# A change to a kernel

A Trainium2 kernel in Tile for eight cores. Each change is traced through the code before it is run; then its result is given, and at the end why.

## The inputs

From the reference program:

~~~python
kernel_name = 'mk_prb_d1_jaxref_r8_5e9536'
~~~

The reference program's inputs, by name, type and shape, before any split over the cores:

~~~text
L0_attn_x: bfloat16 [8, 512, 256]
L0_attn_W_cq: bfloat16 [256, 128]
L0_attn_q_scale: bfloat16 [128]
L0_attn_W_dq_nope: bfloat16 [128, 2048]
L0_attn_W_dq_rope: bfloat16 [128, 1024]
L0_attn_W_ckv: bfloat16 [256, 64]
L0_attn_kv_scale: bfloat16 [64]
L0_attn_W_dk_nope: bfloat16 [64, 2048]
L0_attn_W_dv: bfloat16 [64, 2048]
L0_attn_W_krope: bfloat16 [256, 64]
L0_attn_W_o: bfloat16 [2048, 256]
L0_ffn_gate_w: bfloat16 [256, 32]
L0_ffn_wg: bfloat16 [32, 256, 96]
L0_ffn_wu: bfloat16 [32, 256, 96]
L0_ffn_wd: bfloat16 [32, 96, 256]
L0_ffn_sg: bfloat16 [256, 192]
L0_ffn_su: bfloat16 [256, 192]
L0_ffn_sd: bfloat16 [192, 256]
~~~

## The kernel

This version passes the check below. Lines that stand in the diff are not repeated here, as marked.

~~~python
# ... lines 1 to 3 stand in the diff
import concourse.tile as tile
from concourse import mybir
BF = mybir.dt.bfloat16
F32 = mybir.dt.float32
AF = mybir.ActivationFunctionType
OP = mybir.AluOpType
AX = mybir.AxisListType
S, D, NH, NE, FE = 512, 256, 16, 32, 96
NB = 4
ISQ = float(1.0 / np.sqrt(192.0))
C = 160
NC9 = C // 16
GROUPS = [(3 * i, min(3, NE - 3 * i)) for i in range(11)]
def input_shard_spec():
    a = ("core_a", "core_b", "hbm")
    return {
        "L0_attn_x": (a, None, None),
        "L0_attn_W_dq_nope": (None, a),
        "L0_attn_W_dk_nope": (None, a),
        "L0_attn_W_dv": (None, a),
        "L0_attn_W_o": (a, None),
    }
def _consts():
    i = np.arange(32)
    inv = 1.0 / 10000.0 ** (i * 2.0 / 64)
    ang = np.arange(S)[:, None] * inv[None, :]
    c, s = np.cos(ang), np.sin(ang)
    cT = np.tile(c.T, (4, 1))
    sT = np.tile(s.T, (4, 1))
    sgn = np.where((np.arange(128) // 32) % 2 == 0, -1.0, 1.0)[:, None]
    rope_q = np.stack([cT, sT * sgn], 1)
    ck = c.reshape(NB, 128, 32).transpose(1, 0, 2) / NH
    sk = s.reshape(NB, 128, 32).transpose(1, 0, 2) / NH
    rope_k = np.concatenate([ck, sk], 2)
# ... lines 38 to 49 stand in the diff
    base = (e // 4) * 640 + e % 4
# ... lines 51 to 70 stand in the diff
    with (
        tc.sbuf_pool(name="w", bufs=1) as wp,
        tc.sbuf_pool(name="a", bufs=1) as ap,
        tc.sbuf_pool(name="t", bufs=3) as tp,
        tc.sbuf_pool(name="u", bufs=2) as up,
# ... lines 76 to 134 stand in the diff
        mv = ap.tile([128, NB, 2], F32, name="mv")
        for b in range(NB):
            nc.vector.bn_stats(st[:, b], x[:, b])
            nc.vector.bn_aggr(mv[:, b], st[:, b])
        rstd = ap.tile([128, NB], F32, name="rstd")
        nc.vector.tensor_scalar(rstd[:], mv[:, :, 1], 1e-5, None, OP.add)
        nc.gpsimd.tensor_tensor(rstd[:], rstd[:], mhalf[:, 0:4], OP.pow)
        nmr = ap.tile([128, NB], F32, name="nmr")
        nc.vector.scalar_tensor_tensor(nmr[:], mv[:, :, 0], -1.0, rstd[:], OP.mult, OP.mult)
        xn = ap.tile([128, NB, D], BF, name="xn")
        for b in range(NB):
            nc.vector.tensor_scalar(xn[:, b], x[:, b], rstd[:, b:b + 1], nmr[:, b:b + 1], OP.mult, OP.add)
        ones = wp.tile([128, 128], BF, name="ones")
        nc.gpsimd.memset(ones[:], 1.0)
        xT = ov.tile([128, 2, S], BF, name="xT", offset=18432)
        for k in range(2):
            pt = pm.tile([128, S], BF, name="pt", tag="m", bufs=2)
            for b in range(NB):
                nc.tensor.transpose(pt[:, b * 128:(b + 1) * 128], x[:, b, k::2], ident)
            nc.scalar.copy(xT[:, k], pt[:])
        lg = pm.tile([128, NB, NE], F32, name="lg", tag="m", bufs=2)
# ... lines 156 to 162 stand in the diff
        nc.vector.tensor_copy(gs[:], gsp[:])
        lgt = ap.tile([128, NB, NE], F32, name="lgt")
        lgu = ap.tile([128, NB, NE], F32, name="lgu")
        bc = lambda v: v.unsqueeze(2).to_broadcast([128, NB, NE])
        nc.vector.tensor_tensor(lgu[:], gs[:].unsqueeze(1).to_broadcast([128, NB, NE]), bc(nmr[:]), OP.mult)
        nc.vector.tensor_tensor(lgt[:], lg[:], bc(rstd[:]), OP.mult)
# ... lines 169 to 224 stand in the diff
        i8 = ap.tile([128, NB, 8], U32, name="i8")
        for b in range(NB):
            nc.vector.max_index(i8[:, b], m8[:, b], sc[:, b])
        ej = ap.tile([128, 24], F32, name="ej")
        nc.vector.tensor_copy(ej[:].rearrange("p (b j) -> p b j", b=NB), i8[:, :, 0:6])
        oh = ap.tile([128, 24, NE], F32, name="oh")
        nc.vector.tensor_tensor(oh[:], io[:, 0:32].unsqueeze(1).to_broadcast([128, 24, 32]), ej[:].unsqueeze(2).to_broadcast([128, 24, 32]), OP.is_equal)
        rg = lambda a: io[:, a:a + 32].unsqueeze(1).to_broadcast([128, NB, NE])
        G1 = ap.tile([128, NB, NE], F32, name="G1")
        G2 = ap.tile([128, NB, NE], F32, name="G2")
        nc.vector.scalar_tensor_tensor(G1[:], pos[:], 127.5, rg(68), OP.is_ge, OP.mult)
        nc.vector.scalar_tensor_tensor(G2[:], pos[:], 5.0, rg(36), OP.mult, OP.add)
        nc.vector.tensor_tensor(G1[:], G1[:], G2[:], OP.add)
        for b in range(NB):
            nc.vector.tensor_tensor(oh[:, b * 6:b * 6 + 6], oh[:, b * 6:b * 6 + 6], G1[:, b].unsqueeze(1).to_broadcast([128, 6, NE]), OP.mult)
        psl = ap.tile([128, 24], F32, name="psl")
# ... lines 241 to 334 stand in the diff
            for b in range(NB):
                nc.tensor.transpose(pt[:, b * 128:(b + 1) * 128], src[:, b], ident)
            nc.vector.tensor_scalar(dst[:], pt[:], scale[:], None, OP.mult)
        nqT = ap.tile([128, S], BF, name="nqT")
        tr4(nq, nqT, qsc)
        keyA = ap.tile([128, S], BF, name="keyA")
        tr4(ktA, keyA, ksA)
        keyB = ap.tile([128, S], BF, name="keyB")
# ... lines 343 to 365 stand in the diff
            pu = pgp.tile([FE, S], F32, name="pu", tag="g")
            for w_, pp in ((gw_, pg), (uw_, pu)):
                for q in range(n):
                    for k in range(2):
                        nc.tensor.matmul(pp[:, q * cols:(q + 1) * cols], lhsT=w_(q, k), rhs=rhs(q, k), start=(k == 0), stop=(k == 1))
            nn = n * cols
            th = tp.tile([FE, S], BF, name="th")
            nc.scalar.activation(th[:, 0:nn], pg[:, 0:nn], AF.Tanh, scale=0.5)
            t2 = tp.tile([FE, S], BF, name="t2")
            nc.vector.scalar_tensor_tensor(t2[:, 0:nn], th[:, 0:nn], 1.0, pg[:, 0:nn], OP.add, OP.mult)
            nc.vector.scalar_tensor_tensor(act, t2[:, 0:nn], 0.5, pu[:, 0:nn], OP.mult, OP.mult)
        for e0, n in GROUPS:
            act = tp.tile([FE, 3 * C], BF, name="act")
            ffn(n, lambda q, k: wg[:, e0 + q, k], lambda q, k: wu[:, e0 + q, k],
                lambda q, k: xg[:, (e0 + q) * C:(e0 + q + 1) * C, k], C, act[:, 0:n * C])
            for q in range(n):
                e = e0 + q
# ... lines 383 to 396 stand in the diff
        for c in range(2):
            act = ap.tile([FE, S], BF, name=f"acts{c}")
# ... lines 399 to 404 stand in the diff
            s3 = ps.tile([128, 2, 256], F32, name="s3", tag="s")
            for hh in range(2):
                h = 2 * p + hh
                key = keys[hh]
                s1 = ps.tile([128, S], F32, name="s1", tag="s")
                nc.tensor.matmul(s1[:], lhsT=key[:, 0:128], rhs=qT[:, h], start=True, stop=True)
                nc.scalar.activation(P[:, hh * 1024:hh * 1024 + 512], s1[:], AF.Exp, scale=ISQ)
                s2 = ps.tile([128, S], F32, name="s2", tag="s")
                nc.tensor.matmul(s2[:, 0:384], lhsT=key[:, 128:256], rhs=qT[:, h, 128:512], start=True, stop=True)
                nc.tensor.matmul(s2[:, 384:512], lhsT=key[:, 384:512], rhs=qT[:, h, 384:512], start=True, stop=True)
                nc.scalar.activation(P[:, hh * 1024 + 512:hh * 1024 + 1024], s2[:], AF.Exp, scale=ISQ)
                nc.tensor.matmul(s3[:, hh], lhsT=key[:, 256:384], rhs=qT[:, h, 256:512], start=True, stop=True)
            nc.scalar.activation(P[:, 2048:2560], s3[:].rearrange("p a b -> p (a b)"), AF.Exp, scale=ISQ)
            d1 = P[:, 0:2048].rearrange("p (a b) -> p a b", b=512)[:, :, 0:128]
# ... lines 419 to 428 stand in the diff
                    elif j == 1:
                        o = hh * 1024 + 512 + (i - 1) * 128
                    elif j == 3:
                        o = hh * 1024 + 896
                    else:
                        o = 2048 + hh * 256 + (i - 2) * 128
                    return P[:, o:o + 128]
                for i in range(NB):
                    for j in range(i + 1):
                        nc.tensor.matmul(pv[:, i], lhsT=blk(j, i), rhs=va[:, j], start=(j == 0), stop=(j == i))
                rc = tp.tile([128, NB], F32, name="rc")
                nc.vector.reciprocal(rc[:], pv[:, :, 64])
                nc.vector.tensor_tensor(cn[:, :, hh], pv[:, :, 0:64], rc[:].unsqueeze(2).to_broadcast([128, NB, 64]), OP.mult)
            pt = pm.tile([128, S], BF, name="pt", tag="m", bufs=2)
            for b in range(NB):
                nc.tensor.transpose(pt[:, b * 128:(b + 1) * 128], cn[:, b].rearrange("p a b -> p (a b)"), ident)
            nc.vector.tensor_copy(ctxT[:, p], pt[:])
        ysel = ov.tile([128, 24, D], BF, name="ysel", offset=0)
        for c in range(24):
            nc.gpsimd.indirect_dma_start(out=ysel[:, c], out_offset=None, in_=yd[:].rearrange("g r d -> (g r) d"),
# ... lines 449 to 454 stand in the diff
                nc.tensor.matmul(acc[:], lhsT=ctxT[:, p, b * 128:(b + 1) * 128], rhs=AB[:, p, 128:384], start=(p == 0), stop=False)
            for c in range(2):
                nc.tensor.matmul(acc[:], lhsT=acts[c][:, b * 128:(b + 1) * 128], rhs=wsd[:, c], start=False, stop=False)
            for j in range(6):
# ... lines 459 to 466 stand in the diff
~~~

## The check

Each version is built for the chip and then run in the instruction-level simulator with its race detector on. The run must end, and the outputs must be finite and agree with the reference within bounds. A version can fail by a data race, a semaphore race, a deadlock, NaN or inf, wrong values, a read of memory that it has not written, or a refusal by the build. The simulator fills memory that was never written with NaN and refuses most reads of bytes that still belong to an earlier tile. Tile gives a tile its slot at its first write; tiles of one tag take their slots in the order in which the code first writes them, while other ready work may be reordered; a deadlock over slots is found when the kernel is built. The race detector takes semaphore waits and drains, with what follows from them, as order. Queue order serves between TensorE's matmuls and transposes, except in the row-tile case below; on another engine it does not order a compute instruction's write after an earlier compute instruction's read, whatever the distance. It also counts as data races, when nothing orders them, two engines on one PSUM bank and 32-partition quadrant, reads included; two matmuls from different row tiles of one tiling mode into one bank and quadrant; and two Pool instructions in which different Q7 cores both read or both write the same 16 partitions, the cores being counted from each operand's start partition. A wait on an engine's compute instruction covers its earlier compute instructions. Most reads of SBUF or PSUM bytes last written under another tensor's name are refused, padding included.

## Change 1, to the kernel above

~~~diff
--- before.py
+++ after.py
@@ -1,3 +1,4 @@
+from contextlib import ExitStack
 import numpy as np
 import ml_dtypes
 import concourse.bass as bass
@@ -38,12 +39,15 @@
     t = np.arange(128)
     ident = np.eye(128)
     upper = (t[:, None] < t[None, :]).astype(np.float64)
-    cb = np.concatenate([ident, upper], 1)
-    fold = (t[:, None] % 16 == t[None, :] % 16).astype(np.float64)
-    diag = np.zeros((128, 8, NC9))
+    causal = (t[None, :] >= t[:, None]).astype(np.float64)
+    cb = np.concatenate([ident, upper, causal], 1)
+    fold = (t[:, None] // 8 == t[None, :] % 16).astype(np.float64)
+    diag = np.zeros((128, NC9, 8))
     for p in range(128):
-        diag[p, p // 16, :] = 1
+        diag[p, :, p % 8] = 1
     diag = np.tile(diag.reshape(128, -1), (1, 4))
+    ci = np.concatenate([np.repeat(np.arange(16), 8), np.repeat(np.arange(NC9) - 256, 8)])
+    ci = np.tile(ci, (128, 1))
     tok2 = 2.0 * (np.arange(NB)[None, :] * 128 + t[:, None])
     ch = np.concatenate([fold, diag], 1)
     e = np.arange(32)
@@ -51,20 +55,22 @@
     over = 159 * (e % 4) - 636
     row = lambda v: np.tile(v, (128, 1))
     io = np.concatenate([row(e), tok2, row(base), row(over)], 1)
-    return rope_q, rope_k, cb, ch, io
+    return rope_q, rope_k, cb, ch, io, ci
 def kernel(tc, ins, outs):
     nc = tc.nc
     F16 = mybir.dt.float16
     I32 = mybir.dt.int32
+    I16 = mybir.dt.int16
     U16 = mybir.dt.uint16
     U32 = mybir.dt.uint32
-    rope_q_np, rope_k_np, cb_np, ch_np, io_np = _consts()
+    rope_q_np, rope_k_np, cb_np, ch_np, io_np, ci_np = _consts()
     b16 = lambda a: np.ascontiguousarray(a.astype(ml_dtypes.bfloat16))
     f32 = lambda a: np.ascontiguousarray(a.astype(np.float32))
     rope_q_d = nc.inline_tensor(b16(rope_q_np.reshape(128, -1)), "c_ropeq")
     rope_k_d = nc.inline_tensor(f32(rope_k_np.reshape(128, -1)), "c_ropek")
     cb_d = nc.inline_tensor(b16(cb_np), "c_cb")
     ch_d = nc.inline_tensor(np.ascontiguousarray(ch_np.astype(np.float16)), "c_ch")
+    ci_d = nc.inline_tensor(np.ascontiguousarray(ci_np.astype(np.int16)), "c_ci")
     io_d = nc.inline_tensor(f32(io_np), "c_io")
     I = {k.replace("L0_attn_", "").replace("L0_ffn_", ""): v for k, v in ins.items()}
     out = outs[0]
@@ -76,59 +82,62 @@
         tc.sbuf_pool(name="ov", bufs=1) as ov,
         tc.sbuf_pool(name="ov2", bufs=1) as ov2,
         tc.psum_pool(name="pm", bufs=1) as pm,
-        tc.psum_pool(name="ps", bufs=2) as ps,
-        tc.psum_pool(name="po", bufs=1) as po,
-        tc.psum_pool(name="pg", bufs=1) as pgp,
+        tc.psum_pool(name="ps", bufs=3) as ps,
+        tc.psum_pool(name="pg", bufs=3) as pgp,
         tc.tile_pool(name="dr", bufs=1, space=bass.MemoryType.DRAM) as dr,
+        ExitStack() as ctx,
     ):
         x = ap.tile([128, NB, D], BF, name="x")
         nc.sync.dma_start(x[:], I["x"][0].rearrange("(b p) d -> p b d", p=128))
-        cb = wp.tile([128, 256], BF, name="cb")
+        cb = wp.tile([128, 384], BF, name="cb")
         nc.scalar.dma_start(cb[:], cb_d[:])
-        ident, upper = cb[:, 0:128], cb[:, 128:256]
+        ident, upper, causal = cb[:, 0:128], cb[:, 128:256], cb[:, 256:384]
         gw = wp.tile([128, 2, NE], BF, name="gw")
         nc.sync.dma_start(gw[:], I["gate_w"][:, :].rearrange("(p k) n -> p k n", k=2))
+        wall = wp.tile([128, 2, 256], BF, name="wall")
+        nc.scalar.dma_start(wall[:, :, 0:128], I["W_cq"][:, :].rearrange("(p k) n -> p k n", k=2))
+        nc.sync.dma_start(wall[:, :, 128:192], I["W_ckv"][:, :].rearrange("(p k) n -> p k n", k=2))
+        nc.scalar.dma_start(wall[:, :, 192:256], I["W_krope"][:, :].rearrange("(p k) n -> p k n", k=2))
+        ci = wp.tile([128, 128 + 8 * NC9], I16, name="ci")
+        nc.sync.dma_start(ci[:], ci_d[:])
         wqn = wp.tile([128, 256], BF, name="wqn")
-        nc.scalar.dma_start(wqn[:], I["W_dq_nope"][:, :])
+        nc.sync.dma_start(wqn[:], I["W_dq_nope"][:, :])
         wkv = wp.tile([64, 2, 256], BF, name="wkv")
         nc.sync.dma_start(wkv[:, 0], I["W_dk_nope"][:, :])
-        nc.scalar.dma_start(wkv[:, 1], I["W_dv"][:, :])
+        nc.sync.dma_start(wkv[:, 1], I["W_dv"][:, :])
         wo = wp.tile([128, 2, D], BF, name="wo")
         nc.sync.dma_start(wo[:], I["W_o"][:, :].rearrange("(h p) d -> p h d", p=128))
         kv16 = wp.tile([128, 1], BF, name="kv16")
-        nc.scalar.dma_start(kv16[0:64, :], I["kv_scale"][:].rearrange("(p o) -> p o", o=1))
+        nc.sync.dma_start(kv16[0:64, :], I["kv_scale"][:].rearrange("(p o) -> p o", o=1))
         nc.sync.dma_start(kv16[64:128, :], I["kv_scale"][:].rearrange("(p o) -> p o", o=1))
         io = wp.tile([128, 100], F32, name="io")
         nc.sync.dma_start(io[:], io_d[:])
         ch = wp.tile([128, 128 + 32 * NC9], F16, name="ch")
         nc.sync.dma_start(ch[:], ch_d[:])
         fold, diag = ch[:, 0:128], ch[:, 128:128 + 32 * NC9]
-        wall = wp.tile([128, 2, 256], BF, name="wall")
-        nc.scalar.dma_start(wall[:, :, 0:128], I["W_cq"][:, :].rearrange("(p k) n -> p k n", k=2))
-        nc.sync.dma_start(wall[:, :, 128:192], I["W_ckv"][:, :].rearrange("(p k) n -> p k n", k=2))
-        nc.sync.dma_start(wall[:, :, 192:256], I["W_krope"][:, :].rearrange("(p k) n -> p k n", k=2))
+        ropek = wp.tile([128, NB, 64], F32, name="ropek")
+        nc.sync.dma_start(ropek[:], rope_k_d[:].rearrange("p (b f) -> p b f", b=NB))
         qs16 = wp.tile([128, 1], BF, name="qs16")
         nc.sync.dma_start(qs16[:], I["q_scale"][:].rearrange("(p o) -> p o", o=1))
-        ropek = wp.tile([128, NB, 64], F32, name="ropek")
-        nc.sync.dma_start(ropek[:], rope_k_d[:].rearrange("p (b f) -> p b f", b=NB))
-        wqr = wp.tile([128, 1024], BF, name="wqr")
-        nc.sync.dma_start(wqr[:], I["W_dq_rope"][:, :])
-        ropeq = wp.tile([128, 2, S], BF, name="ropeq")
-        nc.sync.dma_start(ropeq[:], rope_q_d[:].rearrange("p (b f) -> p b f", b=2))
         wg = wp.tile([128, NE, 2, FE], BF, name="wg")
         wu = wp.tile([128, NE, 2, FE], BF, name="wu")
         wd = wp.tile([FE, NE, D], BF, name="wd")
+        wqr = wp.tile([128, 1024], BF, name="wqr")
+        ropeq = wp.tile([128, 2, S], BF, name="ropeq")
         wsg = wp.tile([128, 2, 192], BF, name="wsg")
-        nc.sync.dma_start(wsg[:], I["sg"][:, :].rearrange("(p k) f -> p k f", k=2))
         wsu = wp.tile([128, 2, 192], BF, name="wsu")
-        nc.sync.dma_start(wsu[:], I["su"][:, :].rearrange("(p k) f -> p k f", k=2))
         wsd = wp.tile([FE, 2, D], BF, name="wsd")
-        nc.sync.dma_start(wsd[:], I["sd"][:, :].rearrange("(c f) d -> f c d", f=FE))
         for c in range(4):
             sl = slice(c * 8, c * 8 + 8)
             nc.sync.dma_start(wg[:, sl], I["wg"][sl].rearrange("e (p k) f -> p e k f", k=2))
             nc.sync.dma_start(wu[:, sl], I["wu"][sl].rearrange("e (p k) f -> p e k f", k=2))
             nc.sync.dma_start(wd[:, sl], I["wd"][sl].rearrange("e f d -> f e d"))
+            if c == 0:
+                nc.sync.dma_start(wqr[:], I["W_dq_rope"][:, :])
+                nc.sync.dma_start(ropeq[:], rope_q_d[:].rearrange("p (b f) -> p b f", b=2))
+        nc.sync.dma_start(wsg[:], I["sg"][:, :].rearrange("(p k) f -> p k f", k=2))
+        nc.sync.dma_start(wsu[:], I["su"][:, :].rearrange("(p k) f -> p k f", k=2))
+        nc.sync.dma_start(wsd[:], I["sd"][:, :].rearrange("(c f) d -> f c d", f=FE))
         mhalf = wp.tile([128, 8], F32, name="mhalf")
         nc.gpsimd.memset(mhalf[:], -0.5)
         st = ap.tile([128, NB, 6], F32, name="st")
@@ -156,7 +165,7 @@
         for b in range(NB):
             for k in range(2):
                 nc.tensor.matmul(lg[:, b], lhsT=xT[:, k, b * 128:(b + 1) * 128], rhs=gw[:, k], start=(k == 0), stop=(k == 1))
-        gsp = po.tile([128, NE], F32, name="gsp", tag="o")
+        gsp = pgp.tile([128, NE], F32, name="gsp", tag="g")
         for k in range(2):
             nc.tensor.matmul(gsp[:], lhsT=ones[:], rhs=gw[:, k], start=(k == 0), stop=(k == 1))
         gs = ap.tile([128, NE], F32, name="gs")
@@ -169,56 +178,96 @@
         nc.vector.tensor_tensor(lgt[:], lgt[:], lgu[:], OP.add)
         sc = ap.tile([128, NB, NE], F32, name="sc")
         nc.scalar.activation(sc[:], lgt[:], AF.Exp, scale=-1.0)
-        nc.vector.tensor_scalar(sc[:], sc[:], 1.0, None, OP.add)
-        nc.vector.reciprocal(sc[:], sc[:])
+        nc.vector.tensor_scalar(sc[:], sc[:], -1.0, -1.0, OP.mult, OP.add)
         m8 = ap.tile([128, NB, 8], F32, name="m8")
         scr = ap.tile([128, NB, NE], F32, name="scr")
         for b in range(NB):
             nc.vector.max(m8[:, b], sc[:, b])
-        nc.vector.memset(m8[:, :, 6:8], -1.0)
-        for b in range(NB):
-            nc.vector.match_replace(scr[:, b], m8[:, b], sc[:, b], -4.0)
+        nc.vector.memset(m8[:, :, 6:8], 2.0)
+        for b in range(NB):
+            nc.vector.match_replace(scr[:, b], m8[:, b], sc[:, b], 1.0)
         maskb = ap.tile([128, NB, NE], BF, name="maskb")
-        nc.vector.tensor_scalar(maskb[:], scr[:], -2.0, None, OP.is_lt)
-        pos = po.tile([128, NB, NE], F32, name="pos", tag="o")
+        nc.vector.tensor_scalar(maskb[:], scr[:], 0.0, None, OP.is_ge)
+        pos = pgp.tile([128, NB, NE], F32, name="pos", tag="g")
         for b in range(NB):
             for bb in range(b + 1):
                 nc.tensor.matmul(pos[:, b], lhsT=(upper if bb == b else ones[:]), rhs=maskb[:, bb], start=(bb == 0), stop=(bb == b))
-        posm = ap.tile([128, NB, NE], F32, name="posm")
-        nc.vector.scalar_tensor_tensor(posm[:], maskb[:], -4096.0, pos[:], OP.mult, OP.add)
         posi = ap.tile([128, NB, NE], I32, name="posi")
-        nc.vector.tensor_scalar(posi[:], posm[:], 4096.0, None, OP.add)
-        hi = ap.tile([128, NB, NE], I32, name="hi")
-        nc.vector.tensor_scalar(hi[:], posi[:], 4, None, OP.arith_shift_right)
-        lo = ap.tile([128, NB, NE], I32, name="lo")
-        nc.vector.tensor_scalar(lo[:], posi[:], 15, None, OP.bitwise_and)
-        oa = ov2.tile([128, NB * NE, 16], F16, name="oa", offset=0)
-        nc.vector.tensor_tensor(oa[:], lo[:].rearrange("p b e -> p (b e)").unsqueeze(2).to_broadcast([128, NB * NE, 16]),
-                                io[:, 0:16].unsqueeze(1).to_broadcast([128, NB * NE, 16]), OP.is_equal)
-        obm = ov2.tile([128, NB * NE, NC9], F16, name="obm", offset=4096)
-        nc.vector.tensor_tensor(obm[:], hi[:].rearrange("p b e -> p (b e)").unsqueeze(2).to_broadcast([128, NB * NE, NC9]),
-                                io[:, 0:NC9].unsqueeze(1).to_broadcast([128, NB * NE, NC9]), OP.is_equal)
-        for b in range(NB):
-            o = obm[:, b * NE:(b + 1) * NE].rearrange("p e c -> p (e c)")
+        nc.vector.scalar_tensor_tensor(posi[:], maskb[:], -4096.0, pos[:], OP.mult, OP.add)
+        hi = ap.tile([128, NB * 4, 8], I16, name="hi")
+        nc.vector.tensor_scalar(hi[:], posi[:].rearrange("p b (g e) -> p (b g) e", e=8), 4, None, OP.arith_shift_right)
+        lo = ap.tile([128, NB * 4, 8], I16, name="lo")
+        nc.vector.tensor_scalar(lo[:], posi[:].rearrange("p b (g e) -> p (b g) e", e=8), 15, None, OP.bitwise_and)
+        bi = lambda v, n: v.rearrange("p (c e) -> p c e", e=8).unsqueeze(1).to_broadcast([128, 16, n, 8])
+        obm = ov2.tile([128, NB * 4, NC9, 8], F16, name="obm", offset=4096)
+        nc.vector.tensor_tensor(obm[:], hi[:].unsqueeze(2).to_broadcast([128, 16, NC9, 8]), bi(ci[:, 128:128 + 8 * NC9], NC9), OP.is_equal)
+        for b in range(NB):
+            o = obm[:, b * 4:(b + 1) * 4].rearrange("p g c e -> p (g c e)")
             nc.vector.tensor_scalar(o, o, io[:, 32 + b:33 + b], None, OP.mult)
-        idp = po.tile([128, 4, 8 * NC9], F32, name="idp", tag="o")
+        oa = ov2.tile([128, NB * 4, 16, 8], F16, name="oa", offset=0)
+        nc.vector.tensor_tensor(oa[:], lo[:].unsqueeze(2).to_broadcast([128, 16, 16, 8]), bi(ci[:, 0:128], 16), OP.is_equal)
+        idp = pgp.tile([128, 4, 8 * NC9], F32, name="idp", tag="g")
         for g in range(4):
             for b in range(NB):
-                q = b * NE + g * 8
-                nc.tensor.matmul(idp[:, g], lhsT=oa[:, q:q + 8].rearrange("p e c -> p (e c)"),
-                                 rhs=obm[:, q:q + 8].rearrange("p e c -> p (e c)"), start=(b == 0), stop=(b == NB - 1))
+                q = b * 4 + g
+                nc.tensor.matmul(idp[:, g], lhsT=oa[:, q].rearrange("p c e -> p (c e)"),
+                                 rhs=obm[:, q].rearrange("p c e -> p (c e)"), start=(b == 0), stop=(b == NB - 1))
         idm = ap.tile([128, 32 * NC9], F16, name="idm")
         nc.vector.tensor_tensor(idm[:], idp[:].rearrange("p g c -> p (g c)"), diag, OP.mult)
-        idf = po.tile([128, 32 * NC9], F32, name="idf", tag="o")
+        idf = pgp.tile([128, 32 * NC9], F32, name="idf", tag="g")
         nc.tensor.matmul(idf[:], lhsT=fold, rhs=idm[:], start=True, stop=True)
         idg = ap.tile([128, 32 * NC9], U16, name="idg")
-        nc.vector.tensor_copy(idg[:], idf[:])
+        nc.vector.tensor_copy(idg[:].rearrange("p (g e c) -> p g e c", g=4, e=8), idf[:].rearrange("p (g c e) -> p g e c", g=4, e=8))
         xnT2 = ap.tile([128, S, 2], BF, name="xnT2")
         for k in range(2):
             pt = pm.tile([128, S], BF, name="pt", tag="m", bufs=2)
             for b in range(NB):
                 nc.tensor.transpose(pt[:, b * 128:(b + 1) * 128], xn[:, b, k::2], ident)
             nc.scalar.copy(xnT2[:, :, k], pt[:])
+        kvs2 = wp.tile([128, 1], F32, name="kvs2")
+        nc.gpsimd.tensor_copy(kvs2[:], kv16[:])
+        ptq = pm.tile([128, 2, 128], BF, name="ptq", tag="m", bufs=2)
+        for q in range(2):
+            nc.tensor.transpose(ptq[:, q], wqn[:, q * 128:(q + 1) * 128], ident)
+        wqT = wp.tile([128, 2, 128], BF, name="wqT")
+        nc.scalar.copy(wqT[:], ptq[:])
+        ptk = pm.tile([128, 2, 2, 64], BF, name="ptk", tag="m", bufs=2)
+        for s_ in range(2):
+            for q in range(2):
+                nc.tensor.transpose(ptk[:, s_, q], wkv[:, s_, q * 128:(q + 1) * 128], cb[0:64, 0:64])
+        wkvT = wp.tile([128, 2, 2, 64], BF, name="wkvT")
+        nc.scalar.copy(wkvT[:], ptk[:])
+        ab = wp.tile([128, 384], BF, name="ab")
+        pa = pm.tile([128, 2, 64], F32, name="pa", tag="m", bufs=2)
+        for q in range(2):
+            nc.tensor.matmul(pa[:, 1 - q], lhsT=wqT[:, q], rhs=wkvT[:, 0, q], start=True, stop=True)
+        nc.scalar.copy(ab[:, 0:128], pa[:].rearrange("p a b -> p (a b)"))
+        pb = pm.tile([128, D], F32, name="pb", tag="m", bufs=2)
+        for q in range(2):
+            nc.tensor.matmul(pb[q * 64:q * 64 + 64, :], lhsT=wkvT[:, 1, q], rhs=wo[:, q], start=True, stop=True)
+        nc.scalar.activation(ab[:, 128:384], pb[:], AF.Copy, scale=kvs2[:])
+        AB = wp.tile([128, 8, 384], BF, name="AB")
+        RG = [list(range(8))]
+        with tc.collective(replica_groups=RG, shared_outs=[AB[:]], sems=1) as cc:
+            (recv,) = cc.sems
+            cc.remote_dma_broadcast_einops(AB[:], ab[:], remote_sem=recv, repeat="R p f -> S p R f")
+            cc.wait_inc(recv, 16, acquire=[AB[:]])
+        ss = ap.tile([128, 2, NB], F32, name="ss")
+        junk = ap.tile([128, 128], F32, name="junk")
+        pps = []
+        for hb in range(2):
+            pp = ps.tile([128, 2, 256], F32, name="pp", tag="s")
+            for q in range(2):
+                b = hb * 2 + q
+                for k in range(2):
+                    nc.tensor.matmul(pp[:, q], lhsT=xnT2[:, b * 128:(b + 1) * 128, k], rhs=wall[:, k], start=(k == 0), stop=(k == 1))
+                nc.scalar.activation(junk[:], pp[:, q, 0:128], AF.Square, accum_out=ss[:, 0, b:b + 1])
+                nc.scalar.activation(junk[:, 0:64], pp[:, q, 128:192], AF.Square, accum_out=ss[:, 1, b:b + 1])
+            pps.append(pp)
+        nc.vector.tensor_scalar(ss[:, 0], ss[:, 0], 1.0 / 128, 1e-6, OP.mult, OP.add)
+        nc.vector.tensor_scalar(ss[:, 1], ss[:, 1], 1.0 / 64, 1e-6, OP.mult, OP.add)
+        rs = ap.tile([128, 2, NB], F32, name="rs")
+        nc.gpsimd.tensor_tensor(rs[:], ss[:], mhalf[:].rearrange("p (a b) -> p a b", a=2), OP.pow)
         xg = ov.tile([128, NE * C, 2], BF, name="xg", offset=0)
         for e0, n in GROUPS:
             nc.gpsimd.indirect_copy(xg[:, e0 * C:(e0 + n) * C], xnT2[:], idg[:, e0 * NC9:(e0 + n) * NC9], True)
@@ -241,94 +290,43 @@
         nc.vector.tensor_reduce(psl[:], oh[:], AX.X, OP.add)
         idc = ap.tile([128, 24], I32, name="idc")
         nc.vector.tensor_scalar(idc[:], psl[:], float(NE * C - 1), None, OP.min)
+        r6 = ap.tile([128, NB, 6], F32, name="r6")
+        nc.vector.reciprocal(r6[:], m8[:, :, 0:6])
         wsum = ap.tile([128, NB], F32, name="wsum")
-        nc.vector.tensor_reduce(wsum[:], m8[:, :, 0:6], AX.X, OP.add)
-        nc.vector.tensor_scalar(wsum[:], wsum[:], 1e-20, None, OP.add)
+        nc.vector.tensor_reduce(wsum[:], r6[:], AX.X, OP.add)
+        nc.vector.tensor_scalar(wsum[:], wsum[:], -1e-20, None, OP.add)
         nc.vector.reciprocal(wsum[:], wsum[:])
-        w6 = ap.tile([128, NB, 6], BF, name="w6")
-        nc.vector.tensor_tensor(w6[:], m8[:, :, 0:6], wsum[:].unsqueeze(2).to_broadcast([128, NB, 6]), OP.mult)
-        dg = ap.tile([128, 24, 128], BF, name="dg")
-        nc.vector.tensor_tensor(dg[:], ident.unsqueeze(1).to_broadcast([128, 24, 128]),
-                                w6[:].rearrange("p b j -> p (b j)").unsqueeze(2).to_broadcast([128, 24, 128]), OP.mult)
-        kvs2 = wp.tile([128, 1], F32, name="kvs2")
-        nc.vector.tensor_copy(kvs2[:], kv16[:])
-        ptq = pm.tile([128, 2, 128], BF, name="ptq", tag="m", bufs=2)
-        for q in range(2):
-            nc.tensor.transpose(ptq[:, q], wqn[:, q * 128:(q + 1) * 128], ident)
-        wqT = wp.tile([128, 2, 128], BF, name="wqT")
-        nc.vector.tensor_copy(wqT[:], ptq[:])
-        ptk = pm.tile([128, 2, 2, 64], BF, name="ptk", tag="m", bufs=2)
-        for s_ in range(2):
-            for q in range(2):
-                nc.tensor.transpose(ptk[:, s_, q], wkv[:, s_, q * 128:(q + 1) * 128], cb[0:64, 0:64])
-        wkvT = wp.tile([128, 2, 2, 64], BF, name="wkvT")
-        nc.vector.tensor_copy(wkvT[:], ptk[:])
-        ab = wp.tile([128, 384], BF, name="ab")
-        pa = pm.tile([128, 2, 64], F32, name="pa", tag="m", bufs=2)
-        for q in range(2):
-            nc.tensor.matmul(pa[:, 1 - q], lhsT=wqT[:, q], rhs=wkvT[:, 0, q], start=True, stop=True)
-        nc.vector.tensor_copy(ab[:, 0:128], pa[:].rearrange("p a b -> p (a b)"))
-        pb = pm.tile([128, D], F32, name="pb", tag="m", bufs=2)
-        for q in range(2):
-            nc.tensor.matmul(pb[q * 64:q * 64 + 64, :], lhsT=wkvT[:, 1, q], rhs=wo[:, q], start=True, stop=True)
-        nc.vector.tensor_scalar(ab[:, 128:384], pb[:], kvs2[:], None, OP.mult)
-        AB = wp.tile([128, 8, 384], BF, name="AB")
-        RG = [list(range(8))]
-        with tc.collective(replica_groups=RG, shared_outs=[AB[:]], sems=1) as cc:
-            (recv,) = cc.sems
-            cc.remote_dma_broadcast_einops(AB[:], ab[:], remote_sem=recv, repeat="R p f -> S p R f")
-            cc.wait_inc(recv, 16, acquire=[AB[:]])
+        w6 = ap.tile([128, NB, 6], F32, name="w6")
+        nc.vector.tensor_tensor(w6[:], r6[:], wsum[:].unsqueeze(2).to_broadcast([128, NB, 6]), OP.mult)
         qsc = wp.tile([128, 1], F32, name="qsc")
-        nc.vector.tensor_copy(qsc[:], qs16[:])
+        nc.gpsimd.tensor_copy(qsc[:], qs16[:])
         ksA = wp.tile([128, 1], F32, name="ksA")
-        nc.vector.memset(ksA[0:64, :], 1.0)
-        nc.vector.tensor_copy(ksA[64:128, :], kv16[64:128, :])
+        nc.gpsimd.memset(ksA[0:64, :], 1.0)
+        nc.gpsimd.tensor_copy(ksA[64:128, :], kv16[64:128, :])
         ksB = wp.tile([128, 1], F32, name="ksB")
-        nc.vector.memset(ksB[64:128, :], 1.0)
-        nc.vector.tensor_copy(ksB[0:64, :], kv16[0:64, :])
+        nc.gpsimd.memset(ksB[64:128, :], 1.0)
+        nc.gpsimd.tensor_copy(ksB[0:64, :], kv16[0:64, :])
         wq2 = wp.tile([128, 2, NH, 2, 32], BF, name="wq2")
         for v in range(2):
             for o in range(2):
                 nc.gpsimd.tensor_copy(wq2[:, v, :, o], wqr[:].rearrange("p (h i o) -> p h o i", h=NH, o=2)[:, :, (o + v) % 2])
-        pr = ap.tile([128, NB, 256], F32, name="pr")
-        for hb in range(2):
-            pp = pm.tile([128, 2, 256], F32, name="pp", tag="m", bufs=2)
-            for q in range(2):
-                b = hb * 2 + q
-                for k in range(2):
-                    nc.tensor.matmul(pp[:, q], lhsT=xnT2[:, b * 128:(b + 1) * 128, k], rhs=wall[:, k], start=(k == 0), stop=(k == 1))
-            nc.any.tensor_copy(pr[:, hb * 2:hb * 2 + 2], pp[:])
-        ss = ap.tile([128, 2, NB], F32, name="ss")
-        junk = ap.tile([128, 128], F32, name="junk")
-        for b in range(NB):
-            nc.scalar.activation(junk[:], pr[:, b, 0:128], AF.Square, accum_out=ss[:, 0, b:b + 1])
-            nc.scalar.activation(junk[:, 0:64], pr[:, b, 128:192], AF.Square, accum_out=ss[:, 1, b:b + 1])
-        nc.vector.tensor_scalar(ss[:, 0], ss[:, 0], 1.0 / 128, 1e-6, OP.mult, OP.add)
-        nc.vector.tensor_scalar(ss[:, 1], ss[:, 1], 1.0 / 64, 1e-6, OP.mult, OP.add)
-        rs = ap.tile([128, 2, NB], F32, name="rs")
-        nc.gpsimd.tensor_tensor(rs[:], ss[:], mhalf[:].rearrange("p (a b) -> p a b", a=2), OP.pow)
         nq = ap.tile([128, NB, 128], BF, name="nq")
         ktA = ap.tile([128, NB, 128], BF, name="ktA")
         ktB = ap.tile([128, NB, 128], BF, name="ktB")
         va = ap.tile([128, NB, 65], BF, name="va")
         nc.vector.memset(va[:, :, 64:65], 1.0)
         for b in range(NB):
-            nc.vector.tensor_scalar(nq[:, b], pr[:, b, 0:128], rs[:, 0, b:b + 1], None, OP.mult)
-            nc.vector.tensor_scalar(va[:, b, 0:64], pr[:, b, 128:192], rs[:, 1, b:b + 1], None, OP.mult)
+            nc.vector.tensor_scalar(nq[:, b], pps[b // 2][:, b % 2, 0:128], rs[:, 0, b:b + 1], None, OP.mult)
+            nc.vector.tensor_scalar(va[:, b, 0:64], pps[b // 2][:, b % 2, 128:192], rs[:, 1, b:b + 1], None, OP.mult)
         nc.vector.tensor_copy(ktB[:, :, 0:64], va[:, :, 0:64])
         nc.vector.tensor_copy(ktA[:, :, 64:128], va[:, :, 0:64])
-        ke, ko = pr[:, :, 192:256:2], pr[:, :, 193:256:2]
-        ck, sk = ropek[:, :, 0:32], ropek[:, :, 32:64]
-        k1 = ap.tile([128, NB, 32], F32, name="k1")
-        k2 = ap.tile([128, NB, 32], F32, name="k2")
-        nc.vector.tensor_tensor(k1[:], ke, ck, OP.mult)
-        nc.vector.tensor_tensor(k2[:], ko, sk, OP.mult)
-        nc.vector.tensor_tensor(ktA[:, :, 0:32], k1[:], k2[:], OP.subtract)
-        k3 = ap.tile([128, NB, 32], F32, name="k3")
-        k4 = ap.tile([128, NB, 32], F32, name="k4")
-        nc.vector.tensor_tensor(k3[:], ke, sk, OP.mult)
-        nc.vector.tensor_tensor(k4[:], ko, ck, OP.mult)
-        nc.vector.tensor_tensor(ktA[:, :, 32:64], k3[:], k4[:], OP.add)
+        k4 = ap.tile([128, 4, NB, 32], F32, name="k4")
+        for hb in range(2):
+            bs = slice(hb * 2, hb * 2 + 2)
+            for i, (o, t) in enumerate(((0, 0), (1, 32), (0, 32), (1, 0))):
+                nc.vector.tensor_tensor(k4[:, i, bs], pps[hb][:, :, 192 + o:256:2], ropek[:, bs, t:t + 32], OP.mult)
+        nc.vector.tensor_tensor(ktA[:, :, 0:32], k4[:, 0], k4[:, 1], OP.subtract)
+        nc.vector.tensor_tensor(ktA[:, :, 32:64], k4[:, 2], k4[:, 3], OP.add)
         nc.vector.tensor_copy(ktB[:, :, 64:128], ktA[:, :, 0:64])
         def tr4(src, dst, scale):
             pt = pm.tile([128, S], BF, name="pt", tag="m", bufs=2)
@@ -343,23 +341,6 @@
         tr4(ktB, keyB, ksB)
         keys = [keyA, keyB]
         qT = ap.tile([128, NH, S], BF, name="qT")
-        for p in range(8):
-            pA = ps.tile([128, S], F32, name="pA", tag="s")
-            nc.tensor.matmul(pA[:], lhsT=wq2[:, 0, 2 * p:2 * p + 2].rearrange("p h o i -> p (h o i)"), rhs=nqT[:], start=True, stop=True)
-            m1 = up.tile([128, S], BF, name="m1")
-            nc.vector.tensor_tensor(m1[:], pA[:], ropeq[:, 0], OP.mult)
-            pB = ps.tile([128, S], F32, name="pB", tag="s")
-            nc.tensor.matmul(pB[:], lhsT=wq2[:, 1, 2 * p:2 * p + 2].rearrange("p h o i -> p (h o i)"), rhs=nqT[:], start=True, stop=True)
-            qb = up.tile([128, S], BF, name="qb")
-            nc.scalar.copy(qb[:], pB[:])
-            m2 = up.tile([128, S], BF, name="m2")
-            nc.vector.tensor_tensor(m2[:], qb[:], ropeq[:, 1], OP.mult)
-            nc.vector.tensor_tensor(qT[0:64, 2 * p], m1[0:64], m2[0:64], OP.add)
-            nc.vector.tensor_tensor(qT[64:128, 2 * p + 1], m1[64:128], m2[64:128], OP.add)
-            pl = ps.tile([128, S], F32, name="pl", tag="s")
-            nc.tensor.matmul(pl[:], lhsT=AB[:, p, 0:128], rhs=nqT[:], start=True, stop=True)
-            nc.scalar.copy(qT[0:64, 2 * p + 1], pl[0:64, :])
-            nc.scalar.copy(qT[64:128, 2 * p], pl[64:128, :])
         yd = dr.tile([8, 640, D], BF, name="yd")
         def ffn(n, gw_, uw_, rhs, cols, act):
             pg = pgp.tile([FE, S], F32, name="pg", tag="g")
@@ -383,14 +364,17 @@
                 g, qq = e // 4, e % 4
                 if qq == 0:
                     yb = up.tile([128, 5, D], BF, name="yb")
-                    p5 = pm.tile([128, D], F32, name="p5", tag="r")
+                    rem = []
                 if qq % 2 == 0:
                     py = pm.tile([128, 2, D], F32, name="py", tag="m", bufs=2)
                 nc.tensor.matmul(py[:, qq % 2], lhsT=act[:, q * C:q * C + 128], rhs=wd[:, e], start=True, stop=True)
-                nc.tensor.matmul(p5[32 * qq:32 * qq + 32, :], lhsT=act[:, q * C + 128:q * C + 160], rhs=wd[:, e], start=True, stop=True)
+                rem.append((act, q * C + 128))
                 if qq % 2 == 1:
                     nc.any.tensor_copy(yb[:, qq - 1:qq + 1], py[:])
                 if qq == 3:
+                    p5 = pm.tile([128, D], F32, name="p5", tag="m", bufs=2)
+                    for r, (a_, o_) in enumerate(rem):
+                        nc.tensor.matmul(p5[32 * r:32 * r + 32, :], lhsT=a_[:, o_:o_ + 32], rhs=wd[:, g * 4 + r], start=True, stop=True)
                     nc.any.tensor_copy(yb[:, 4], p5[:])
                     nc.sync.dma_start(yd[g].rearrange("(p c) d -> p c d", c=5), yb[:])
         acts = []
@@ -399,6 +383,23 @@
             ffn(1, lambda q, k: wsg[:, k, c * FE:(c + 1) * FE], lambda q, k: wsu[:, k, c * FE:(c + 1) * FE],
                 lambda q, k: xnT2[:, :, k], S, act[:])
             acts.append(act)
+        for p in range(8):
+            pA = ps.tile([128, S], F32, name="pA", tag="s")
+            nc.tensor.matmul(pA[:], lhsT=wq2[:, 0, 2 * p:2 * p + 2].rearrange("p h o i -> p (h o i)"), rhs=nqT[:], start=True, stop=True)
+            m1 = up.tile([128, S], BF, name="m1")
+            nc.vector.tensor_tensor(m1[:], pA[:], ropeq[:, 0], OP.mult)
+            pB = ps.tile([128, S], F32, name="pB", tag="s")
+            nc.tensor.matmul(pB[:], lhsT=wq2[:, 1, 2 * p:2 * p + 2].rearrange("p h o i -> p (h o i)"), rhs=nqT[:], start=True, stop=True)
+            qb = up.tile([128, S], BF, name="qb")
+            nc.scalar.copy(qb[:], pB[:])
+            m2 = up.tile([128, S], BF, name="m2")
+            nc.vector.tensor_tensor(m2[:], qb[:], ropeq[:, 1], OP.mult)
+            nc.vector.tensor_tensor(qT[0:64, 2 * p], m1[0:64], m2[0:64], OP.add)
+            nc.vector.tensor_tensor(qT[64:128, 2 * p + 1], m1[64:128], m2[64:128], OP.add)
+            pl = ps.tile([128, S], F32, name="pl", tag="s")
+            nc.tensor.matmul(pl[:], lhsT=AB[:, p, 0:128], rhs=nqT[:], start=True, stop=True)
+            nc.scalar.copy(qT[0:64, 2 * p + 1], pl[0:64, :])
+            nc.scalar.copy(qT[64:128, 2 * p], pl[64:128, :])
         ctxT = ov2.tile([128, 8, S], BF, name="ctxT", offset=0)
         for p in range(8):
             P = up.tile([128, 2560], BF, name="P")
@@ -419,10 +420,10 @@
             d2 = P[:, 0:2048].rearrange("p (a b) -> p a b", b=1024)[:, :, 896:1024]
             d3 = P[:, 2048:2560].rearrange("p (a b) -> p a b", b=256)[:, :, 0:128]
             for dd, n in ((d1, 4), (d2, 2), (d3, 2)):
-                nc.gpsimd.affine_select(dd, dd, pattern=[[0, n], [1, 128]], compare_op=OP.is_ge, fill=0.0, base=0, channel_multiplier=-1)
+                nc.vector.tensor_tensor(dd, dd, causal.unsqueeze(1).to_broadcast([128, n, 128]), OP.mult)
             cn = tp.tile([128, NB, 2, 64], BF, name="cn")
             for hh in range(2):
-                pv = po.tile([128, NB, 65], F32, name="pv", tag="o")
+                pv = pgp.tile([128, NB, 65], F32, name="pv", tag="g")
                 def blk(j, i):
                     if j == 0:
                         o = hh * 1024 + i * 128
@@ -449,6 +450,12 @@
                                          in_offset=bass.IndirectOffsetOnAxis(ap=idc[:, c:c + 1], axis=0))
         ob = ap.tile([128, NB, D], BF, name="ob")
         every = ap.tile([128, NB, 8, D], BF, name="every")
+        dg = ap.tile([128, 24, 128], BF, name="dg")
+        w24 = w6[:].rearrange("p b j -> p (b j)")
+        for c in range(24):
+            nc.vector.tensor_scalar(dg[:, c], ident, w24[:, c:c + 1], None, OP.mult)
+        cc = ctx.enter_context(tc.collective(replica_groups=RG, shared_outs=[every[:]], sems=4))
+        recv = list(cc.sems)
         for b in range(NB):
             acc = ps.tile([128, D], F32, name="acc", tag="s")
             for p in range(8):
@@ -459,8 +466,7 @@
                 c0 = b * 6 + j
                 nc.tensor.matmul(acc[:], lhsT=dg[:, c0], rhs=ysel[:, c0], start=False, stop=(j == 5))
             nc.vector.tensor_tensor(ob[:, b], acc[:], x[:, b], OP.add)
-            with tc.collective(replica_groups=RG, shared_outs=[every[:, b]], sems=1) as cc:
-                (recv,) = cc.sems
-                cc.remote_dma_broadcast_einops(every[:, b], ob[:, b], remote_sem=recv, repeat="R p f -> S p R f")
-                cc.wait_inc(recv, 16, acquire=[every[:, b]])
+            cc.remote_dma_broadcast_einops(every[:, b], ob[:, b], remote_sem=recv[b], repeat="R p f -> S p R f")
+        for b in range(NB):
+            cc.wait_inc(recv[b], 16, acquire=[every[:, b]])
             nc.sync.dma_start(out[:, b * 128:(b + 1) * 128].rearrange("r p d -> p r d"), every[:, b])
~~~

### Trace

1. Hunks in order.
- Imports gain `ExitStack`.
- `_consts`: `causal`, `fold`, `diag` and `ci` are new or re-laid.
- Pools: `ps` bufs 3 and `pg` bufs 3; `po` is removed.
- Loads are reordered; `cb` is 384 wide.
- Router: negated scores, int16 `hi`/`lo`, a new one-hot layout, and PSUM tag "g" for `gsp`, `pos`, `idp`, `idf`.
- The weight-product block and the `AB` collective move up; some copies go to ScalarE and Pool.
- `pp` stays in PSUM (tag "s") and `pr` goes.
- `r6`/`w6` replace the old weights; `qsc`, `ksA`, `ksB` go to Pool; `k4` is merged.
- The `qT` loop moves after the ffn.
- `p5` is batched through `rem` under tag "m".
- The mask becomes a VectorE multiply; `pv` takes tag "g".
- `dg` is built late, and one collective with four semaphores stays open to the end.

2. PSUM space. Tag "m" takes 2 banks, "s" 3 and "g" 3, which is 8 of 8. Tag "r" has no tile left, since `p5` now says `tag="m", bufs=2`. The largest tiles are `pp` at 2*256*4 = 2048 B, `idp` at 320*4 = 1280 B and `pv` at 260*4 = 1040 B. Each fits in one bank, and the total is exactly full.

3. Slots of "g". The first writes come as `gsp`, `pos`, `idp`, `idf`, then `pg`/`pu`, then `pv`. `pos` is read late, by `G1` and `G2`, so it holds its slot while `idp` and `idf` use the other two. Could the ffn block those reads? `G1` needs only `pos` and `io`, neither of which waits on the ffn. No cycle forms.

4. Slots of "s". Two `pp` tiles live until `nq`, `va` and `k4`. Of those, `nq` and `va` need `rs`, which needs `ss` from ScalarE reading the same `pp`; no other "s" tile is wanted on the way. `pA` comes later in code. Within one `pp`, ScalarE reads half 0 while TensorE would write half 1 in the same bank. Tile orders any pair of engines on one bank of a tensor, so this serialises. The half-1 `start=True` clears the bits of the bank; half 0 has ended its group, and the Trainium skill's PSUM page says that only bits, not data, are cleared.

5. Scores. `sc` becomes -(1+exp(-l)), negative and monotone in the sigmoid, so `max` gives the same six. `m8[:, :, 6:8]` is 2.0 and cannot match a negative score. Replaced entries become 1.0, and `OP.is_ge` 0.0 marks exactly them. `max_index` still reads the six true values. `r6` is minus the sigmoid, `wsum` is negative, and the product is positive again with the sign of 1e-20 adjusted. The values agree.

6. Positions. A chosen entry has `posi = pos - 4096`, an unchosen one `pos`. For pos = 37, chosen: -4059 >> 4 = -254, and `ci` holds c-256, so c = 2; -4059 & 15 = 5, giving slot 2*16+5 = 37. Unchosen `hi` is 0 to 31 and never equals -256 to -247. Does the int16 output keep the sign? The low 16 bits of the shifted word are the int16 value. The page on VectorE operands says that bit mode passes raw bits and writes back the low half for uint16; int16 differs only in the later reading. The Trainium skill does not say whether the builder objects to mixed integer widths; a small risk stays.

7. One-hot layout. `oa[:, q]` has columns (c, e), so row p of `idp` is lo = p//8, e = p%8. `diag[p, :, p % 8]` keeps the matching e. `fold` is p//8 == m%16, so output row m receives lo = m%16, replicated over eight groups of 16. `idf` columns are (g c e), and the copy to `idg` reorders them to (g e c), expert-major, as `idg[:, e0 * NC9:...]` expects. For g=0, e=7, c=9 the source is column 79 and the target 79; for e=1, c=0 the source is 1 and the target 10. `obm` spans 4096 to 6656 and `oa` 0 to 4096, disjoint. At most three free dims occur.

8. Early block. `kvs2` is written by Pool before ScalarE scales `pb` with it. Every operand of `ptq`, `ptk`, `pa`, `pb` is loaded earlier, and `cb[0:64, 0:64]` is still the identity. The Pool copies read SBUF only. The ScalarE `Copy` with a [P,1] scale is an ordinary affine form.

9. Pool cores. `ksA[64:128]` and `kv16[64:128]` start at partition 64, so cores 0-3 serve them, while the `kvs2` copy reads the same `kv16` rows with cores 4-7. Is that pair ordered? In code order, `kvs2` is waited on by the `ab` activation; the Square activations follow on ScalarE; `ss` waits on them, and the Pool `rs` waits on `ss`, ahead of `ksA`. The chain runs through waits, so it orders the pair while the Square activations stay behind the `ab` activation and `ksA` stays behind `rs`. If the scheduler moves `ksA` ahead, the pair is two reads of `kv16`, with no shared byte written. On the literal rule such a pair, or the neighbouring `qsc` copy and `ksB[64:128]` memset, could count as a race. No two of these instructions write the same bytes. This remains the open doubt.

10. `k4`. The four products are ke*ck, ko*sk, ke*sk, ko*ck; the slice 192+o:256:2 gives 32 elements. Each has one PSUM input and one SBUF input. The subtract and add match the removed lines.

11. `rem`. Experts 0-3 use act 0 (q 0-2) and act 1 (q 0); 4-7 use act 1 and act 2; 28-31 use act 9 (e 28, 29) and act 10 (30, 31). At most two `act` tiles are held of three. `wd[:, g*4+r]` pairs correctly, and the outputs start at 0, 32, 64, 96 as before. `p5` takes a "m" slot freed by an already copied `py`, so no deadlock appears.

12. Attention mask. `causal[p, f]` is f >= p, the same test as the select with multiplier -1. Views of 4, 2 and 2 blocks match the broadcast shapes. P is finite, so multiplying by 0 gives 0. The moved `qT` loop needs `AB`, `nqT`, `wq2` and `ropeq`, all written above it.

13. Tail. `dg[:, c]` takes a fp32 [P,1] scalar from `w24` and is written before its matmul. Each `every[:, b]` has its own semaphore `recv[b]`, waited to 16 with its own acquire before the output DMA, so no broadcast can fill another's count. `ctx` is the last context item and closes before the pools. `pr` (4096 B) goes, and the additions are a few hundred bytes.

14. Weighing. Numerics, banks and slots close. What is left is the Pool start partition of step 9, possible but with no conflicting bytes, and lesser builder doubts in steps 6 and 13. The riskiest new access is the ScalarE and VectorE reading of `pp` in PSUM, closed by the three "s" slots and Tile's bank ordering. The forecast is a pass, with a data race on Pool as the likeliest alternative.

Verdict before the run: it passes the check (chance of passing: 63 in 100).

### Result

The version was refused by the build.

~~~text
AssertionError: tensor_scalar: the bit-vector op pair op0=arith_shift_right, op1=bypass needs in0 and out of the same dtype, got in0 dt.int32 and out dt.int16 (the compiler back end: "TSP bitVec op cannot do cast, so input/output dtype must match")
~~~

## Trying a fix

The message refuses a `tensor_scalar` with op0=arith_shift_right and op1=bypass because in0 is dt.int32 and out is dt.int16. That is the write of `hi` from `posi`: the change declared `hi` as `I16` while `posi` stayed `I32`. The next call, `bitwise_and` into `lo`, has the same mismatch. Step 6 suspected mixed widths but went on. A repair has to give each bit operation one dtype. Making `posi` `I16` cures both and keeps the 16-bit one-hot inputs; widening `hi` and `lo` would give those up. With `-4096.0` a chosen entry is negative, and a shift of a 16-bit value would depend on sign extension. With `4096.0` a chosen entry is pos+4096, at most 4607, so `hi` is 256+c, and `ci` must hold c+256.

~~~diff
--- before.py
+++ after.py
@@ -47,5 +47,5 @@
         diag[p, :, p % 8] = 1
     diag = np.tile(diag.reshape(128, -1), (1, 4))
-    ci = np.concatenate([np.repeat(np.arange(16), 8), np.repeat(np.arange(NC9) - 256, 8)])
+    ci = np.concatenate([np.repeat(np.arange(16), 8), np.repeat(np.arange(NC9) + 256, 8)])
     ci = np.tile(ci, (128, 1))
     tok2 = 2.0 * (np.arange(NB)[None, :] * 128 + t[:, None])
@@ -193,6 +193,6 @@
             for bb in range(b + 1):
                 nc.tensor.matmul(pos[:, b], lhsT=(upper if bb == b else ones[:]), rhs=maskb[:, bb], start=(bb == 0), stop=(bb == b))
-        posi = ap.tile([128, NB, NE], I32, name="posi")
-        nc.vector.scalar_tensor_tensor(posi[:], maskb[:], -4096.0, pos[:], OP.mult, OP.add)
+        posi = ap.tile([128, NB, NE], I16, name="posi")
+        nc.vector.scalar_tensor_tensor(posi[:], maskb[:], 4096.0, pos[:], OP.mult, OP.add)
         hi = ap.tile([128, NB * 4, 8], I16, name="hi")
         nc.vector.tensor_scalar(hi[:], posi[:].rearrange("p b (g e) -> p (b g) e", e=8), 4, None, OP.arith_shift_right)
~~~

Both bit operations now read and write int16, and no value is negative: pos 37 gives 4133, 258 and 5. Unchosen `hi` stays at most 31, away from 256 to 265. The build stopped early, so a second fault may show. The main one is on Pool: `qsc` over 128 partitions beside the `ksA[64:128]` and `ksB[64:128]` instructions, which start at partition 64 and use other Q7 cores on the same partitions. That weighs about even. Chance of passing: 50 in 100.

The patched version was refused by the build.

~~~text
ValueError: I-264 (InstTensorScalarPtr): tensor_scalar cannot apply op0=arith_shift_right, op1=bypass to an input of type int16, and the compiler refuses the program. arith_shift_right, or a left shift followed by a right shift, needs a 32-bit input. Copy the input to int32 or uint32, shift there, and copy the result back
~~~

### A second try, on top of the first

The dtype mismatch of the first message is gone, but the patch fell short: the message refuses arith_shift_right, op1=bypass, on an int16 input and asks for a 32-bit one. The first try made `posi` `I16`, so the shift into `hi` read int16. A repair can shift in int32 and copy back, since `hi` and `lo` should stay int16 for the one-hot compares. `posi` becomes `I32`, both bit operations write int32 tiles, and two copies narrow them. The patch also mends the doubt of step 9, which no run has shown yet: `qsc` writes partitions 64 to 127 with cores 4 to 7, while the `ksA[64:128]` copy and `ksB[64:128]` memset write them with cores 0 to 3. Those two lines return to VectorE.

~~~diff
--- before.py
+++ after.py
@@ -193,10 +193,14 @@
             for bb in range(b + 1):
                 nc.tensor.matmul(pos[:, b], lhsT=(upper if bb == b else ones[:]), rhs=maskb[:, bb], start=(bb == 0), stop=(bb == b))
-        posi = ap.tile([128, NB, NE], I16, name="posi")
+        posi = ap.tile([128, NB, NE], I32, name="posi")
         nc.vector.scalar_tensor_tensor(posi[:], maskb[:], 4096.0, pos[:], OP.mult, OP.add)
+        hi32 = ap.tile([128, NB * 4, 8], I32, name="hi32")
+        nc.vector.tensor_scalar(hi32[:], posi[:].rearrange("p b (g e) -> p (b g) e", e=8), 4, None, OP.arith_shift_right)
         hi = ap.tile([128, NB * 4, 8], I16, name="hi")
-        nc.vector.tensor_scalar(hi[:], posi[:].rearrange("p b (g e) -> p (b g) e", e=8), 4, None, OP.arith_shift_right)
+        nc.vector.tensor_copy(hi[:], hi32[:])
+        lo32 = ap.tile([128, NB * 4, 8], I32, name="lo32")
+        nc.vector.tensor_scalar(lo32[:], posi[:].rearrange("p b (g e) -> p (b g) e", e=8), 15, None, OP.bitwise_and)
         lo = ap.tile([128, NB * 4, 8], I16, name="lo")
-        nc.vector.tensor_scalar(lo[:], posi[:].rearrange("p b (g e) -> p (b g) e", e=8), 15, None, OP.bitwise_and)
+        nc.vector.tensor_copy(lo[:], lo32[:])
         bi = lambda v, n: v.rearrange("p (c e) -> p c e", e=8).unsqueeze(1).to_broadcast([128, 16, n, 8])
         obm = ov2.tile([128, NB * 4, NC9, 8], F16, name="obm", offset=4096)
@@ -303,7 +307,7 @@
         ksA = wp.tile([128, 1], F32, name="ksA")
         nc.gpsimd.memset(ksA[0:64, :], 1.0)
-        nc.gpsimd.tensor_copy(ksA[64:128, :], kv16[64:128, :])
+        nc.vector.tensor_copy(ksA[64:128, :], kv16[64:128, :])
         ksB = wp.tile([128, 1], F32, name="ksB")
-        nc.gpsimd.memset(ksB[64:128, :], 1.0)
+        nc.vector.memset(ksB[64:128, :], 1.0)
         nc.gpsimd.tensor_copy(ksB[0:64, :], kv16[0:64, :])
         wq2 = wp.tile([128, 2, NH, 2, 32], BF, name="wq2")
~~~

Both bit operations are int32 to int32, as in the kernel before the change, and the copies carry at most 287 and 15, exact in fp32 and int16. The new tiles add 1024 bytes per partition and `posi` grows by 256, which the removed 4096 of `pr` likely covers. The listed Pool compute operands now start at partition 0. A later fault may still show, in the mixed int16 and F16 compares, the collective kept open or left-out lines. Chance of passing: 68 in 100.

The patched version passed the check.

The pass confirms that int32 bit operations with separate narrowing copies cure the fault; this version was not run on a chip. It keeps the int16 inputs of the compares, at the price of two more tiles and copies. The `4096.0` and the new `ci` stay from the first try; neither message asks for them. The Pool move was not tested alone and gives up part of the change. The try calls it a mend, but no run showed a race there: `qsc`, `ksA` and `ksB` are separate tiles and share no bytes, while the check's rule speaks of 16 partitions.

## Why change 1 failed

Two build rules, both from the messages, decide the case: a bit-vector `tensor_scalar` does not cast, and an arithmetic right shift takes only a 32-bit input. So matching the two widths at 16 bits satisfies the first rule and breaks the second. In the kernel before the change `posi`, `hi` and `lo` were all `I32`, which kept both rules. The `bitwise_and` into `lo` had the same mixed pair; no run tested it alone.

On a chip. The build refuses this version, so no program exists and nothing reaches a chip.

The trace in hindsight. Step 6 had the right line and then left mixed integer widths as "a small risk". It took an int32 stream to be narrowed on the write of a bit operation. The Trainium skill's page on VectorE scalar operands says that in raw-bit mode the stream converters pass raw bits, and its uint16 case has 16 bits on both sides. Comparing the declarations of `posi`, `hi` and `lo` would have raised the question before the run, and step 14 should have ranked it above the Pool doubt.

Step 2's list of the largest PSUM tiles is incomplete: `py`, `pg`, `pu`, `pA`, `s1` and others also take 2048 B per partition, more than `idp` or `pv`. Each still fits in one bank, so the count of 8 banks stands.

Step 9's Pool doubt did not cause either refusal, since both came from the build. Neither refusal settles that doubt, because the race detector never saw the refused versions. The chain orders the `kv16` reads only while the `ksA` copy stays behind `rs`, as the step says, and the patched version moved two of the lines to VectorE in the same step as the cure.

Step 14 speaks of a builder doubt in step 13, but step 13 states none.

To carry over. When a tile feeding a VectorE shift or bitwise op, or its output tile, is narrowed, compare the dtypes of in0 and out on every such op: a bit-vector `tensor_scalar` does not cast, and an arithmetic right shift, or a left shift followed by a right shift, needs a 32-bit input, so narrow in a separate copy afterwards.
